# Reordered prologue: weight-load pacing, first layer-norm tiles, Q/K projections and the first window's softmax

A Trainium2 kernel in raw Bass for eight cores, reviewed for correctness before it was run.

## The reference

~~~python
import numpy as np
import jax
import jax.numpy as jnp
def _softmax(x, axis=-1):
    return jax.nn.softmax(x, axis=axis)
def _gelu(x):
    return jax.nn.gelu(x, approximate=True)
def _silu(x):
    return jax.nn.silu(x)
def _sigmoid(x):
    return jax.nn.sigmoid(x)
def _layernorm(x, axis=-1, eps=1e-5):
    m = jnp.mean(x, axis=axis, keepdims=True)
    v = jnp.var(x, axis=axis, keepdims=True)
    return (x - m) / jnp.sqrt(v + eps)
def _scatter_add(tgt, idx, src, axis=0):
    return tgt.at[idx].add(src)
def _segment_sum(src, seg, n):
    return jax.ops.segment_sum(src, seg, n)
kernel_name = 'mk_prb_d1_jaxref_1024_a4d800'
def setup_inputs(seed: int = 0):
    np.random.seed(seed)
    _w = jnp.asarray
    def _L0_attn_setup():
        import jax, jax.numpy as jnp
        import numpy as np
        B, S, H = (2, 8192, 1024)
        NUM_HEADS = 16
        HEAD_DIM = H // NUM_HEADS
        KERNEL = 7
        DILATION = 1
        SCALE = 1.0 / np.sqrt(HEAD_DIM)
        key = jax.random.key(seed)
        ks = jax.random.split(key, 9)
        init = 0.02
        return {'hidden_states': jax.random.normal(ks[0], (B, S, H), dtype=jnp.float32), 'w_q': jax.random.normal(ks[1], (H, H), dtype=jnp.float32) * init, 'b_q': jnp.zeros((H,), dtype=jnp.float32), 'w_k': jax.random.normal(ks[2], (H, H), dtype=jnp.float32) * init, 'b_k': jnp.zeros((H,), dtype=jnp.float32), 'w_v': jax.random.normal(ks[3], (H, H), dtype=jnp.float32) * init, 'b_v': jnp.zeros((H,), dtype=jnp.float32), 'w_o': jax.random.normal(ks[4], (H, H), dtype=jnp.float32) * init, 'b_o': jnp.zeros((H,), dtype=jnp.float32)}
    _L0_attn_in = _L0_attn_setup()
    def _L0_ffn_setup():
        import jax, jax.numpy as jnp
        import numpy as np
        EPS = 1e-05
        @jax.custom_vjp
        def ste_quantize(w):
            scale = jnp.maximum(jnp.mean(jnp.abs(w)), EPS)
            return jnp.clip(jnp.round(w / scale), -1.0, 1.0)
        def _ste_fwd(w):
            return (ste_quantize(w), None)
        def _ste_bwd(_, g):
            return (g,)
        ste_quantize.defvjp(_ste_fwd, _ste_bwd)
        key = jax.random.key(seed)
        k1, k2 = jax.random.split(key)
        x = jax.random.normal(k1, (8, 8192, 1024), dtype=jnp.float32)
        weight = jax.random.normal(k2, (1024, 1024), dtype=jnp.float32) * 0.02
        return {'x': x, 'weight': weight}
    _L0_ffn_in = _L0_ffn_setup()
    _d = {
        "L0_attn_hidden_states": _L0_attn_in["hidden_states"],
        "L0_attn_w_q": _L0_attn_in["w_q"],
        "L0_attn_b_q": _L0_attn_in["b_q"],
        "L0_attn_w_k": _L0_attn_in["w_k"],
        "L0_attn_b_k": _L0_attn_in["b_k"],
        "L0_attn_w_v": _L0_attn_in["w_v"],
        "L0_attn_b_v": _L0_attn_in["b_v"],
        "L0_attn_w_o": _L0_attn_in["w_o"],
        "L0_attn_b_o": _L0_attn_in["b_o"],
        "L0_ffn_weight": _L0_ffn_in["weight"],
    }
    _x0 = _d["L0_attn_hidden_states"]
    _d["L0_attn_hidden_states"] = jax.random.normal(jax.random.fold_in(jax.random.key(seed), 1), (2, 16384, 1024), dtype=_x0.dtype)
    del _x0
    return _d
def reference(L0_attn_hidden_states, L0_attn_w_q, L0_attn_b_q, L0_attn_w_k, L0_attn_b_k, L0_attn_w_v, L0_attn_b_v, L0_attn_w_o, L0_attn_b_o, L0_ffn_weight):
    def _L0_attn_ref(hidden_states, w_q, b_q, w_k, b_k, w_v, b_v, w_o, b_o):
        import jax, jax.numpy as jnp
        import numpy as np
        B, S, H = (2, 8192, 1024)
        NUM_HEADS = 16
        HEAD_DIM = H // NUM_HEADS
        KERNEL = 7
        DILATION = 1
        SCALE = 1.0 / np.sqrt(HEAD_DIM)
        b, s, h = hidden_states.shape
        q = hidden_states @ w_q + b_q
        k = hidden_states @ w_k + b_k
        v = hidden_states @ w_v + b_v
        q = q.reshape(b, s, NUM_HEADS, HEAD_DIM).transpose(0, 2, 1, 3)
        k = k.reshape(b, s, NUM_HEADS, HEAD_DIM).transpose(0, 2, 1, 3)
        v = v.reshape(b, s, NUM_HEADS, HEAD_DIM).transpose(0, 2, 1, 3)
        offsets = (jnp.arange(KERNEL) - KERNEL // 2) * DILATION
        idx = jnp.arange(s)[:, None] + offsets[None, :]
        valid = (idx >= 0) & (idx < s)
        idx_c = jnp.clip(idx, 0, s - 1)
        k_win = k[:, :, idx_c, :]
        v_win = v[:, :, idx_c, :]
        scores = jnp.einsum('bhsd,bhskd->bhsk', q, k_win) * SCALE
        scores = jnp.where(valid[None, None], scores, -jnp.inf)
        attn = jax.nn.softmax(scores, axis=-1)
        out = jnp.einsum('bhsk,bhskd->bhsd', attn, v_win)
        out = out.transpose(0, 2, 1, 3).reshape(b, s, h)
        return out @ w_o + b_o
    def _L0_ffn_ref(x, weight):
        import jax, jax.numpy as jnp
        import numpy as np
        EPS = 1e-05
        @jax.custom_vjp
        def ste_quantize(w):
            scale = jnp.maximum(jnp.mean(jnp.abs(w)), EPS)
            return jnp.clip(jnp.round(w / scale), -1.0, 1.0)
        def _ste_fwd(w):
            return (ste_quantize(w), None)
        def _ste_bwd(_, g):
            return (g,)
        ste_quantize.defvjp(_ste_fwd, _ste_bwd)
        w_ternary = ste_quantize(weight)
        scale = jnp.maximum(jnp.mean(jnp.abs(weight)), EPS)
        return jnp.einsum('bsi,oi->bso', x, w_ternary * scale)
    x = L0_attn_hidden_states
    xn = _layernorm(x, axis=-1)
    x = x + _L0_attn_ref(xn, L0_attn_w_q, L0_attn_b_q, L0_attn_w_k, L0_attn_b_k, L0_attn_w_v, L0_attn_b_v, L0_attn_w_o, L0_attn_b_o) + _L0_ffn_ref(xn, L0_ffn_weight)
    return x
~~~

## The kernel before

This version passed the check below.

~~~python
import contextlib
import ml_dtypes
import numpy as np
import concourse.bass as bass
import concourse.mybir as mybir
from concourse.bass_utils import run_bass_kernel_spmd
F32 = mybir.dt.float32
BF16 = mybir.dt.bfloat16
AF = mybir.ActivationFunctionType
ALU = mybir.AluOpType
AX = mybir.AxisListType
H = 1024
NH = 16
NC = 8
OWN = 4096
TQ = 122
KW = 128
NW = 34
BW = 4
NB = (NW + BW - 1) // BW
BQ = BW * TQ
BK = BQ + KW - TQ
NL = 33
NO = OWN // KW
RT = 5
RC = RT * KW
AR = 2 * KW
ROWS = NL * KW
NEG = -1.0e30
def nwin(b):
    return min(BW, NW - BW * b)
def own_rows(i):
    return min(TQ, OWN - TQ * i)
def first_tile(b):
    return BQ * b // KW
def last_tile(b):
    return (TQ * (BW * b + nwin(b)) + KW - TQ - 1) // KW
def out_block(t):
    return min(b for b in range(NB) if first_tile(b) <= t and t + 1 <= last_tile(b))
def out_step(t):
    return (KW * t + KW - 1) // TQ
class Queues:
    def __init__(self):
        self.items = {e: [] for e in ("sync", "gpsimd", "tensor", "vector", "scalar")}
        self.count = {}
        self.point = {}
        self.seen = {e: {} for e in self.items}
    def do(self, eng, f, key=None):
        sem = None
        if key is not None:
            sem = eng
            self.count[sem] = self.count.get(sem, 0) + 1
            self.point[key] = (sem, self.count[sem])
        self.items[eng].append((f, sem, 1))
    def dma(self, eng, slot, f, key):
        self.count[slot] = self.count.get(slot, 0) + 16
        self.point[key] = (slot, self.count[slot])
        self.items[eng].append((f, slot, 16))
    def need(self, eng, *keys):
        for key in keys:
            sem, value = self.point[key]
            if self.seen[eng].get(sem, 0) < value:
                self.seen[eng][sem] = value
                self.items[eng].append((None, sem, value))
def build_program():
    nc = bass.Bass("TRN2", target_bir_lowering=False)
    x_h = nc.dram_tensor("x", [ROWS, H], F32, kind="ExternalInput").ap()
    w_h = {n: nc.dram_tensor(n, [H, H], F32, kind="ExternalInput").ap()
           for n in ("wq", "wk", "wv", "wo", "wft")}
    bias_h = nc.dram_tensor("bias", [128, 24], F32, kind="ExternalInput").ap()
    bo_h = nc.dram_tensor("bo", [128, H], F32, kind="ExternalInput").ap()
    id_h = nc.dram_tensor("idm", [128, 128], BF16, kind="ExternalInput").ap()
    mk_h = nc.dram_tensor("mk", [128, 3 * KW], F32, kind="ExternalInput").ap()
    out_h = nc.dram_tensor("out", [OWN, H], F32, kind="ExternalOutput").ap()
    q = Queues()
    NX, NR, NP = 3, 4, 3
    tile_of = {out_step(t): t for t in range(NO)}
    slots = (["cm", "cb", "ci", "bo"] + [f"{n}{k}" for n in ("wq", "wk", "wv", "wo") for k in range(2)] + [f"x{k}" for k in range(5)] + [f"r{k}" for k in range(NR)]
             + [f"o{k}" for k in range(NR)] + [f"t{k}{j}" for k in range(3) for j in range(RT)] + [f"te{k}" for k in range(2)]
             + [f"f{k}" for k in range(8)])
    with contextlib.ExitStack() as st:
        def sb(name, cols, dt):
            return st.enter_context(nc.sbuf_tensor(name, [128, cols], dt))
        def ps(name, cols=1024, dt=F32):
            return st.enter_context(nc.psum_tensor(name, [128, cols], dt))
        w_b = {n: sb(n + "_b", 8 * H, BF16) for n in ("wq", "wk", "wv", "wo", "wft")}
        xnt = [sb(f"xnt{k}", 8 * RC, BF16) for k in range(3)]
        qt = [sb(f"qt{k}", 8 * BQ + 8, BF16) for k in range(2)]
        kt = [sb(f"kt{k}", 8 * BK, BF16) for k in range(2)]
        v_sb = [sb(f"v{k}", H, BF16) for k in range(2)]
        x_sb = [sb(f"x{k}", H, F32) for k in range(NX)]
        xn = [sb(f"xn{k}", H, BF16) for k in range(2)]
        sm = [sb(f"sm{k}", 8 * KW, F32) for k in range(2)]
        en = [sb(f"en{k}", 8 * KW, BF16) for k in range(2)]
        et2 = sb("et", 2 * H, BF16)
        et = [et2[:, H * k:H * k + H] for k in range(2)]
        idm = sb("idm_sb", 128, BF16)
        att = sb("att", 8 * AR, BF16)
        xr = [sb(f"xr{k}", H, F32) for k in range(NR)]
        brow = sb("brow", H, F32)
        mk = sb("mk_sb", 3 * KW, F32)
        bias = sb("bias_sb", 24, F32)
        bq8 = sb("bq8", 8, F32)
        bvb = sb("bvb", 8 * 128, BF16)
        ones = sb("ones", 128, F32)
        cst = sb("cst", 4, F32)
        bst = [sb(f"bst{k}", 12, F32) for k in range(2)]
        mv = [sb(f"mv{k}", 4, F32) for k in range(2)]
        nmx = [sb(f"nmx{k}", 8, F32) for k in range(2)]
        den = [sb(f"den{k}", 8, F32) for k in range(2)]
        rec = [sb(f"rec{k}", 8, F32) for k in range(2)]
        wab = sb("wab", 16, F32)
        p_p, p_s, p_f = ps("p_p", 512 * NP), ps("p_s"), ps("p_f")
        p_a = ps("p_a", 512)
        p_t = [p_a[:, :].bitcast(BF16), p_f[:, 0:512].bitcast(BF16)]
        wf32 = ([xr[k][:, :] for k in range(NR)]
                + [xnt[2][:, 2 * H * k:2 * H * k + 2 * H].bitcast(F32) for k in range(2)]
                + [et2[:, :].bitcast(F32), att[:, :].bitcast(F32)])
        sems = {n: st.enter_context(nc.semaphore("s_" + n))
                for n in ["sync", "gpsimd", "tensor", "vector", "scalar"] + slots}
        block = st.enter_context(nc.Block())
        def rows_of(b, c, row, n):
            lo = c * RC + row - KW * first_tile(b)
            return xnt[b % 3][:, lo:lo + n]
        def weight_load(n, half, parts=(0, 1)):
            cols = slice(512 * half, 512 * half + 512)
            for k in parts:
                q.dma("gpsimd", f"{n}{half}", lambda e, k=k: e.dma_start(
                    w_b[n][:, 4 * k * H:(4 * k + 4) * H].rearrange("p (c n) -> p c n", c=4, n=H)[:, :, cols],
                    w_h[n][512 * k:512 * k + 512, cols].rearrange("(c p) n -> p c n", c=4, p=128)),
                    ("w", n, half))
        def constant_load():
            q.dma("sync", "cb", lambda e: e.dma_start(bias[:, :], bias_h[:, :]), "bias")
            q.dma("sync", "cm", lambda e: e.dma_start(mk[:, :], mk_h[:, :]), "mk")
        def consts():
            q.do("vector", lambda e: e.memset(ones[:, :], 1.0))
            q.do("vector", lambda e: e.memset(cst[:, 0:1], 1e-5))
            for k in range(2):
                q.do("vector", lambda e, k=k: e.memset(en[k][:, :], 0.0), "en0")
            for k in range(2):
                q.do("vector", lambda e, k=k: e.memset(qt[k][:, 8 * BQ:8 * BQ + 8], 0.0), "qt0")
            q.do("vector", lambda e: e.memset(cst[:, 1:2], -0.5), "cst")
        def bias_forms():
            q.need("vector", "bias")
            q.do("vector", lambda e: e.tensor_scalar_mul(bq8[:, :], bias[:, 0:8], 0.125), "bq8")
            q.do("vector", lambda e: e.tensor_copy(
                bvb[:, :].rearrange("p (c n) -> p c n", c=8, n=128),
                bias[:, 16:24][:, :, None].broadcast_to([128, 8, 128])), "bvb")
        def x_at(r):
            return {3: sm[0], 4: sm[1]}.get(r, x_sb[r % NX])
        def x_load(r):
            if r >= 5:
                q.need("sync", ("xn", {6: 0, 7: 1}.get(r, r - NX)))
            q.dma("sync", f"x{r % 5}", lambda e: e.dma_start(
                x_at(r)[:, :], x_h[KW * r:KW * r + KW, :]), ("x", r))
        def stats(r):
            xs, bs, m = x_at(r), bst[r % 2], mv[r % 2]
            q.need("vector", ("x", r), "cst")
            for k in range(2):
                q.do("vector", lambda e, k=k: e.bn_stats(
                    bs[:, 6 * k:6 * k + 6], xs[:, 512 * k:512 * k + 512]), ("bst", r, k))
            q.need("vector", ("bst", r, 1))
            if r >= 2:
                q.need("vector", ("xn", r - 2))
            q.do("vector", lambda e: e.bn_aggr(m[:, 0:2], bs[:, 0:12]), ("mv", r))
        def rstd(r):
            m = mv[r % 2]
            q.need("scalar", ("mv", r))
            q.do("scalar", lambda e: e.activation(
                m[:, 2:3], m[:, 1:2], AF.Ln, bias=cst[:, 0:1]), ("ln", r))
            q.need("scalar", ("ln", r))
            q.do("scalar", lambda e: e.activation(
                m[:, 3:4], m[:, 2:3], AF.Exp, scale=cst[:, 1:2]), ("rstd", r))
        def normalise(r):
            xs, m, xo = x_at(r), mv[r % 2], xn[r % 2]
            q.need("vector", ("rstd", r))
            if r >= 2:
                q.need("vector", *xn_read[r - 2])
            q.do("vector", lambda e: e.tensor_scalar(
                xo[:, :], xs[:, :], m[:, 0:1], m[:, 3:4], ALU.subtract, ALU.mult), ("xn", r))
        xn_read = {r: [] for r in range(NL)}
        def region_free(eng, b):
            if b == 2:
                q.need(eng, ("ternk", 4), ("ternk", 5))
            if b >= 3:
                t = max(t for t in range(NO) if out_block(t) == b - 3)
                q.need(eng, ("f", t), ("v", BW * (b - 3) + BW - 1), ("qk", b - 3))
        def region_at(b, r):
            lo = KW * (r - first_tile(b))
            return xnt[b % 3][:, :].rearrange("p (c n) -> p c n", c=8, n=RC)[:, :, lo:lo + KW]
        def xn_by_dma(b, r):
            q.need("sync", ("xn", r))
            region_free("sync", b)
            q.dma("sync", f"t{b % 3}{r - first_tile(b)}", lambda e: e.dma_start_transpose(region_at(b, r), xn[r % 2][:, :]),
                  ("xnt", b, r))
            xn_read[r].append(("xnt", b, r))
        t_last = {}
        def xn_by_pe(r, *blocks):
            q.need("tensor", ("xn", r), "idm")
            if r >= 2:
                q.need("tensor", t_last[r - 2])
            for c in range(8):
                q.do("tensor", lambda e, c=c: e.transpose(
                    p_t[r % 2][:, KW * c:KW * c + KW], xn[r % 2][:, 128 * c:128 * c + 128], idm[:, :]),
                    ("txn", r) if c == 7 else None)
            xn_read[r].append(("txn", r))
            for b in blocks:
                q.need("scalar", ("txn", r))
                q.do("scalar", lambda e, b=b: e.copy(
                    region_at(b, r), p_t[r % 2].rearrange("p (c n) -> p c n", c=8, n=KW)), ("xnt", b, r))
                t_last[r] = ("xnt", b, r)
        jobs = [0]
        def next_bank():
            n = jobs[0]
            jobs[0] += 1
            if n >= NP:
                q.need("tensor", ("pev", n - NP))
            return n, p_p[:, 512 * (n % NP):512 * (n % NP) + 512]
        def tiles_of(b):
            return range(first_tile(b), last_tile(b) + 1)
        def q_job(b, c):
            n, bank = next_bank()
            m = TQ * nwin(b)
            q.need("tensor", ("w", "wq", c // 4), *[("xnt", b, r) for r in tiles_of(b)])
            for k in range(8):
                q.do("tensor", lambda e, k=k: e.matmul(
                    bank[:, 0:m],
                    w_b["wq"][:, k * H + 128 * c:k * H + 128 * c + 128],
                    rows_of(b, k, BQ * b + 3, m),
                    start=(k == 0), stop=(k == 7)), ("pj", n) if k == 7 else None)
            q.need("scalar", ("pj", n), "bq8")
            if b >= 2:
                q.need("scalar", ("s", BW * (b - 2) + BW - 1, 1))
            q.do("scalar", lambda e: e.activation(
                qt[b % 2][:, c * BQ:c * BQ + m], bank[:, 0:m], AF.Identity,
                bias=bq8[:, c:c + 1], scale=0.125), ("pev", n))
            q.point[("q", b, c)] = q.point[("pev", n)]
        def k_job(b, c, by="vector"):
            n, bank = next_bank()
            m = TQ * nwin(b) + KW - TQ
            q.need("tensor", ("w", "wk", c // 4), *[("xnt", b, r) for r in tiles_of(b)])
            for k in range(8):
                q.do("tensor", lambda e, k=k: e.matmul(
                    bank[:, 0:m],
                    w_b["wk"][:, k * H + 128 * c:k * H + 128 * c + 128],
                    rows_of(b, k, BQ * b, m),
                    start=(k == 0), stop=(k == 7)), ("pj", n) if k == 7 else None)
            q.point[("qk", b)] = q.point[("pj", n)]
            q.need(by, ("pj", n), "bias")
            if b >= 2:
                q.need(by, ("s", BW * (b - 2) + BW - 1, 1))
            to = kt[b % 2][:, c * BK:c * BK + m]
            if by == "vector":
                q.do("vector", lambda e: e.tensor_scalar(
                    to, bank[:, 0:m], bias[:, 8 + c:9 + c], None, ALU.add), ("pev", n))
            else:
                q.do("scalar", lambda e: e.activation(
                    to, bank[:, 0:m], AF.Identity, bias=bias[:, 8 + c:9 + c]), ("pev", n))
            q.point[("k", b, c)] = q.point[("pev", n)]
        v_open = {}
        def v_job(i, jh):
            b, w = divmod(i, BW)
            n, bank = next_bank()
            q.need("tensor", ("w", "wv", jh), *[("xnt", b, r) for r in tiles_of(b)])
            for k in range(8):
                q.do("tensor", lambda e, k=k: e.matmul(
                    bank, rows_of(b, k, TQ * i, KW),
                    w_b["wv"][:, k * H + 512 * jh:k * H + 512 * jh + 512],
                    start=(k == 0), stop=(k == 7)), ("pj", n) if k == 7 else None)
            if jh == 1:
                q.point[("v", i)] = q.point[("pj", n)]
            v_open[(i, jh)] = (n, bank)
        def v_evict(i, jh):
            n, bank = v_open.pop((i, jh))
            q.need("scalar", ("pj", n))
            if i >= 2:
                q.need("scalar", ("av", i - 2, 1))
            q.do("scalar", lambda e: e.copy(v_sb[i % 2][:, 512 * jh:512 * jh + 512], bank), ("pev", n))
            q.point[("vsb", i, jh)] = q.point[("pev", n)]
        def scores(i, hf):
            b, w = divmod(i, BW)
            q.need("tensor", "qt0")
            for c in range(4 * hf, 4 * hf + 4):
                q.need("tensor", ("q", b, min(c + 1, 7)), ("k", b, c))
            if i >= 1 or hf:
                q.need("tensor", ("sadd", i, 0) if hf else ("sadd", i - 1, 1))
            for c in range(4 * hf, 4 * hf + 4):
                for par in range(2):
                    col = 512 * par + KW * (c % 4)
                    rows = slice(64 * par, 64 * par + 64)
                    q.do("tensor", lambda e, c=c, col=col, rows=rows: e.matmul(
                        p_s[:, col:col + KW],
                        qt[b % 2][rows, c * BQ + w * TQ:c * BQ + w * TQ + KW],
                        kt[b % 2][rows, c * BK + w * TQ:c * BK + w * TQ + KW],
                        start=True, stop=True),
                        ("s", i, hf) if (c % 4 == 3 and par == 1) else None)
        def heads(t, n=TQ):
            return t[0:n, :].rearrange("p (h n) -> p h n", h=8, n=KW)
        def mask_max(i, hf):
            mt = 0 if i == 0 else (2 if i == NW - 1 else 1)
            q.need("vector", ("s", i, hf), "mk")
            if i >= 1:
                q.need("vector", ("en", i - 1, hf))
            q.do("vector", lambda e: e.tensor_tensor(
                heads(sm[hf]), heads(p_s),
                mk[0:TQ, KW * mt:KW * mt + KW][:, None, :].broadcast_to([TQ, 8, KW]),
                ALU.add), ("sadd", i, hf))
            q.need("vector", ("sadd", i, hf))
            if i >= 1:
                q.need("vector", ("exp", i - 1, hf))
            q.do("vector", lambda e: e.tensor_reduce(
                nmx[hf][0:TQ, :], heads(sm[hf]), AX.X, ALU.max, negate=True), ("nmx", i, hf))
        def exps(i, hf, of=range(8)):
            q.need("scalar", ("nmx", i, hf))
            if i >= 1:
                q.need("scalar", ("rec", i - 1, hf))
            for h in of:
                q.do("scalar", lambda e, h=h: e.activation(
                    sm[hf][0:TQ, KW * h:KW * h + KW], sm[hf][0:TQ, KW * h:KW * h + KW], AF.Exp,
                    bias=nmx[hf][0:TQ, h:h + 1], accum_out=den[hf][0:TQ, h:h + 1]),
                    ("exp", i, hf) if h == 7 else None)
        def weights(i, hf):
            q.need("vector", ("exp", i, hf))
            q.do("vector", lambda e: e.reciprocal(rec[hf][0:TQ, :], den[hf][0:TQ, :]), ("rec", i, hf))
            q.need("vector", ("rec", i, hf))
            if i >= 1:
                q.need("vector", ("et", i - 1, hf))
            else:
                q.need("vector", "en0")
            q.do("vector", lambda e: e.tensor_tensor(
                heads(en[hf]), heads(sm[hf]),
                rec[hf][0:TQ, :][:, :, None].broadcast_to([TQ, 8, KW]), ALU.mult), ("en", i, hf))
        def e_transpose(i, hf):
            q.need("sync", ("en", i, hf), ("av", i - 1, hf) if i >= 1 else ("ternk", 6))
            q.dma("sync", f"te{hf}", lambda e: e.dma_start_transpose(
                et[hf].rearrange("p (h n) -> p h n", h=8, n=KW), en[hf][:, :]), ("et", i, hf))
        def att_v(i, hf):
            q.need("tensor", ("et", i, hf), ("vsb", i, hf))
            if i >= 1 or hf:
                q.need("tensor", ("att", i, 0) if hf else ("att", i - 1, 1))
            for c in range(4):
                for par in range(2):
                    col, h = TQ * c, 4 * par + c
                    q.do("tensor", lambda e, c=4 * hf + c, par=par, col=col, h=h: e.matmul(
                        p_a[64 * par:64 * par + 64, col:col + TQ],
                        v_sb[i % 2][:, 128 * c + 64 * par:128 * c + 64 * par + 64],
                        et[hf][:, KW * h:KW * h + TQ],
                        start=True, stop=True), ("av", i, hf) if (c == 3 and par == 1) else None)
        def att_evict(i, hf):
            n = own_rows(i)
            q.need("scalar", ("av", i, hf))
            if i == 0:
                q.need("scalar", ("ternk", 7))
            if TQ * i + n > AR:
                q.need("scalar", ("o", (TQ * i + n - 1 - AR) // KW))
            done = 0
            while done < n:
                at = (TQ * i + done) % AR
                m = min(n - done, AR - at)
                q.do("scalar", lambda e, done=done, at=at, m=m: e.activation(
                    att[:, :].rearrange("p (c n) -> p c n", c=8, n=AR)[:, 4 * hf:4 * hf + 4, at:at + m],
                    p_a[:, 0:4 * TQ].rearrange("p (c n) -> p c n", c=4, n=TQ)[:, :, done:done + m],
                    AF.Copy, scale=wab[:, 13:14]), ("att", i, hf))
                done += m
        def p_out(t):
            return p_s if t == NO - 1 else p_f
        def f_proj(t):
            b = out_block(t)
            acc = p_out(t)
            q.need("tensor", "wft", *[("xnt", b, r) for r in (t, t + 1)])
            if t == NO - 1:
                q.need("tensor", ("sadd", NW - 1, 1))
            elif t >= 1:
                q.need("tensor", ("out", t - 1))
            for k in range(8):
                for jh in range(2):
                    q.do("tensor", lambda e, k=k, jh=jh: e.matmul(
                        acc[:, 512 * jh:512 * jh + 512], rows_of(b, k, KW * t + 3, KW),
                        w_b["wft"][:, k * H + 512 * jh:k * H + 512 * jh + 512],
                        start=(k == 0), stop=False), ("f", t) if (k == 7 and jh == 1) else None)
        def o_proj(t):
            i = out_step(t)
            acc = p_out(t)
            q.need("tensor", ("w", "wo", 0), ("w", "wo", 1), ("att", i, 0))
            order = [(k, jh) for k in range(8) for jh in range(2)]
            if t == NO - 1:
                order = [(k, jh) for kh in range(2) for jh in range(2) for k in range(4 * kh, 4 * kh + 4)]
            for k, jh in order:
                if (k, jh) == (4, 0):
                    q.need("tensor", ("att", i, 1))
                lo = k * AR + KW * t % AR
                q.do("tensor", lambda e, k=k, jh=jh, lo=lo: e.matmul(
                    acc[:, 512 * jh:512 * jh + 512], att[:, lo:lo + KW],
                    w_b["wo"][:, k * H + 512 * jh:k * H + 512 * jh + 512],
                    start=False, stop=(k == 7)), ("oh", t, jh) if k == 7 else None)
            q.point[("o", t)] = q.point[("oh", t, 1)]
        def xr_load(t):
            q.need("sync", ("st", t - NR) if t >= NR else ("ternk", t))
            q.dma("sync", f"r{t % NR}", lambda e: e.dma_start(
                xr[t % NR][:, :], x_h[3 + KW * t:3 + KW * t + KW, :]), ("xr", t))
        def xr_bias(t):
            q.need("gpsimd", ("xr", t), "brow")
            q.do("gpsimd", lambda e: e.tensor_tensor(
                xr[t % NR][:, :], xr[t % NR][:, :], brow[:, :], ALU.add), ("xrb", t))
        def out_add(t):
            q.need("vector", ("o", t), ("xrb", t))
            q.do("vector", lambda e: e.scalar_tensor_tensor(
                xr[t % NR][:, :], p_f[:, :], wab[:, 12:13], xr[t % NR][:, :], ALU.mult, ALU.add),
                ("out", t))
        def store(t):
            q.need("sync", ("out", t))
            q.dma("sync", f"o{t % NR}", lambda e: e.dma_start(
                out_h[KW * t:KW * t + KW, :], xr[t % NR][:, :]), ("st", t))
        def wf_load(k):
            q.dma("sync", f"f{k}", lambda e: e.dma_start(
                wf32[k], w_h["wft"][128 * k:128 * k + 128, :]), ("wf", k))
        def wf_abs(k, by):
            q.need(by, ("wf", k))
            if by == "vector":
                q.do("vector", lambda e: e.tensor_reduce(
                    wab[:, k:k + 1], wf32[k], AX.X, ALU.add, apply_absolute_value=True), ("wabs", k))
            else:
                q.do("scalar", lambda e: e.activation(
                    w_b["wft"][:, k * H:(k + 1) * H], wf32[k], AF.Abs, accum_out=wab[:, k:k + 1]),
                    ("wabs", k))
        def wf_scale():
            q.need("vector", *[("wabs", k) for k in range(8)])
            q.do("vector", lambda e: e.tensor_reduce(
                wab[:, 8:9], wab[:, 0:8], AX.X, ALU.add), "wsum")
            q.need("tensor", "wsum", t_last[7])
            q.do("tensor", lambda e: e.matmul(
                p_f[:, 0:1], ones[:, :], wab[:, 8:9], start=True, stop=True), "wtot")
            q.need("vector", "wtot")
            q.do("vector", lambda e: e.tensor_scalar(
                wab[:, 9:10], p_f[:, 0:1], 1.0 / (H * H), 1e-5, ALU.mult, ALU.max), "wscale")
            q.need("vector", "wscale")
            q.do("vector", lambda e: e.tensor_scalar_mul(wab[:, 12:13], wab[:, 9:10], -1.0), "wneg")
            q.need("vector", "wneg")
            q.do("vector", lambda e: e.reciprocal(wab[:, 13:14], wab[:, 12:13]))
            q.do("vector", lambda e: e.tensor_scalar_mul(wab[:, 10:11], wab[:, 9:10], 0.5))
            q.do("vector", lambda e: e.tensor_scalar_mul(wab[:, 11:12], wab[:, 9:10], -0.5), "wthr")
        def wf_tern(j, k):
            up = w_b["wft"][:, k * H:(k + 1) * H]
            dn = brow[:, 512 * (j % 2):512 * (j % 2) + 512].bitcast(BF16)
            q.need("vector", "wthr")
            if j >= 2:
                q.need("vector", ("tern", j - 2))
            q.do("vector", lambda e: e.tensor_scalar(
                dn, wf32[k], wab[:, 10:11], None, ALU.is_gt), ("wup", k))
            q.need("vector", ("wup", k))
            q.do("vector", lambda e: e.scalar_tensor_tensor(
                up, wf32[k], wab[:, 11:12], dn, ALU.is_lt, ALU.subtract), ("tern", j))
            q.point["wft"] = q.point[("ternk", k)] = q.point[("tern", j)]
        def bias_half(jh):
            n, bank = next_bank()
            q.need("tensor", ("w", "wo", jh), "bvb")
            for k in range(8):
                q.do("tensor", lambda e, k=k: e.matmul(
                    bank, bvb[:, 128 * k:128 * k + 128],
                    w_b["wo"][:, k * H + 512 * jh:k * H + 512 * jh + 512],
                    start=(k == 0), stop=(k == 7)), ("pj", n) if k == 7 else None)
            q.need("vector", ("pj", n), "bo")
            q.do("vector", lambda e: e.tensor_tensor(
                brow[:, 512 * jh:512 * jh + 512], bank, brow[:, 512 * jh:512 * jh + 512],
                ALU.add), ("pev", n))
            q.point["brow"] = q.point[("pev", n)]
        def bias_row():
            bias_half(0)
            bias_half(1)
        x_load(0)
        q.dma("sync", "ci", lambda e: e.dma_start(idm[:, :], id_h[:, :]), "idm")
        for r in (1, 2, 3):
            x_load(r)
        constant_load()
        q.need("gpsimd", ("x", 1))
        weight_load("wq", 0, (0,))
        q.need("gpsimd", ("x", 2))
        weight_load("wq", 0, (1,))
        q.need("sync", ("w", "wq", 0))
        x_load(4)
        consts()
        stats(0)
        rstd(0)
        for r in range(1, 4):
            stats(r)
            normalise(r - 1)
            rstd(r)
            xn_by_pe(r - 1, 0)
        bias_forms()
        normalise(3)
        for r in (5, 6, 7):
            x_load(r)
        q.need("gpsimd", ("x", 6))
        weight_load("wq", 1)
        weight_load("wk", 0)
        weight_load("wk", 1)
        xn_by_pe(3, 0, 1)
        for c in range(4):
            q_job(0, c)
            if c >= 1:
                stats(3 + c)
                rstd(3 + c)
                normalise(3 + c)
            if c >= 2:
                xn_by_pe(2 + c, 1)
        stats(7)
        rstd(7)
        normalise(7)
        xn_by_pe(6, 1)
        xn_by_pe(7, 1)
        q.need("sync", ("w", "wk", 0))
        for k in range(8):
            wf_load(k)
        q.need("gpsimd", ("wf", 5))
        weight_load("wv", 0)
        weight_load("wv", 1)
        weight_load("wo", 0)
        weight_load("wo", 1)
        for r in range(8, 8 + NX):
            x_load(r)
        for k in range(8):
            wf_abs(k, "vector")
        terns = list(enumerate((6, 7, 4, 5, 0, 1, 2, 3)))
        def some_terns(lo, hi):
            for j, k in terns[lo:hi]:
                wf_tern(j, k)
        for b, c in ([(1, c) for c in range(4)] + [(0, c) for c in range(4, 8)]
                     + [(1, c) for c in range(4, 8)]):
            q_job(b, c)
        for c in range(8):
            k_job(0, c, "scalar")
        scores(0, 0)
        mask_max(0, 0)
        k_job(1, 0, "scalar")
        k_job(1, 1, "scalar")
        wf_scale()
        some_terns(0, 2)
        scores(0, 1)
        mask_max(0, 1)
        some_terns(2, 4)
        for c in range(2, 8):
            k_job(1, c, "scalar")
            exps(0, (c - 2) // 3, ((0, 1), (2, 3, 4), (5, 6, 7))[(c - 2) % 3])
            if c == 5:
                weights(0, 0)
                some_terns(4, 6)
        v_job(0, 0)
        v_evict(0, 0)
        v_job(0, 1)
        v_evict(0, 1)
        weights(0, 1)
        e_transpose(0, 0)
        e_transpose(0, 1)
        def stats_of_step(s):
            b = 2 + s // BW
            r = first_tile(b) + 1 + s % BW if b < NB else NL
            return r if b < NB and r <= last_tile(b) else None
        def layer_norm_step(s):
            b, r = 2 + s // BW, stats_of_step(s)
            if r is not None:
                if s == 0:
                    stats(r)
                    rstd(r)
                normalise(r)
                if s % BW == 0:
                    xn_by_dma(b, r - 1)
                xn_by_dma(b, r)
                if r + NX < NL:
                    x_load(r + NX)
        def output_step(s):
            before = tile_of.get(s - 1)
            if before is not None:
                out_add(before)
                store(before)
        for s in range(NW):
            b, w = divmod(s, BW)
            n = s + 1
            t = tile_of.get(s)
            after = stats_of_step(s + 1)
            qk = b >= 1 and b + 1 < NB
            if qk or n == NW:
                output_step(s)
                layer_norm_step(s)
            if qk:
                for c in (2 * w, 2 * w + 1):
                    q_job(b + 1, c)
                    k_job(b + 1, c)
            if n < NW:
                scores(n, 0)
                mask_max(n, 0)
                v_job(n, 0)
                v_evict(n, 0)
                if qk:
                    exps(n, 0)
                v_job(n, 1)
                v_evict(n, 1)
                if not qk:
                    output_step(s)
                scores(n, 1)
                mask_max(n, 1)
                if not qk:
                    layer_norm_step(s)
            if t is not None and t + 2 < NO and t >= 1:
                xr_load(t + 2)
            if t is not None and t >= 1:
                xr_bias(t)
            if after is not None:
                stats(after)
            if qk and n < NW:
                weights(n, 0)
            att_v(s, 0)
            att_evict(s, 0)
            if not qk and n < NW:
                exps(n, 0)
                weights(n, 0)
            if n < NW:
                e_transpose(n, 0)
            if t is not None:
                f_proj(t)
            if s == 0:
                some_terns(6, 8)
            if n < NW:
                exps(n, 1, range(4))
            att_v(s, 1)
            att_evict(s, 1)
            if n < NW:
                exps(n, 1, range(4, 8))
            if after is not None:
                rstd(after)
            if n < NW:
                weights(n, 1)
                e_transpose(n, 1)
            if s == 0:
                q.need("sync", "wft")
                q.dma("sync", "bo", lambda e: e.dma_start(brow[:, :], bo_h[:, :]), "bo")
                for k in range(3):
                    xr_load(k)
            if t == 0:
                bias_row()
                xr_bias(0)
            if t is not None:
                o_proj(t)
        t = NO - 1
        for jh in range(2):
            cols = slice(512 * jh, 512 * jh + 512)
            q.need("vector", ("oh", t, jh), ("xrb", t))
            q.do("vector", lambda e, cols=cols: e.scalar_tensor_tensor(
                xr[t % NR][:, cols], p_out(t)[:, cols], wab[:, 12:13], xr[t % NR][:, cols],
                ALU.mult, ALU.add), ("outh", jh))
            q.need("sync", ("outh", jh))
            q.dma("sync", f"o{t % NR}", lambda e, cols=cols: e.dma_start(
                out_h[KW * t:KW * t + KW, cols], xr[t % NR][:, cols]), ("st", t))
        for t in range(NO - NR, NO):
            q.need("sync", ("st", t))
        def run(e, items):
            for f, sem, n in items:
                if f is None:
                    e.wait_ge(sems[sem], n)
                elif sem is None:
                    f(e)
                else:
                    f(e).then_inc(sems[sem], n)
        @block.sync
        def _(e):
            run(e, q.items["sync"])
        @block.gpsimd
        def _(e):
            run(e, q.items["gpsimd"])
        @block.tensor
        def _(e):
            run(e, q.items["tensor"])
        @block.vector
        def _(e):
            run(e, q.items["vector"])
        @block.scalar
        def _(e):
            run(e, q.items["scalar"])
    return nc
def make_masks(core):
    t = np.arange(128)[:, None]
    j = np.arange(KW)[None, :]
    band = (j >= t) & (j <= t + 6)
    m = np.stack([band, band, band])
    half = NC // 2
    if core % half == 0:
        m[0][:, :3] = False
    if core % half == half - 1:
        m[2][:, OWN + 3 - TQ * (NW - 1):] = False
    add = np.where(m, np.float32(0.0), np.float32(NEG)).astype(np.float32)
    return np.ascontiguousarray(add.transpose(1, 0, 2).reshape(128, 3 * KW))
def kernel(L0_attn_hidden_states, L0_attn_w_q, L0_attn_b_q, L0_attn_w_k, L0_attn_b_k,
           L0_attn_w_v, L0_attn_b_v, L0_attn_w_o, L0_attn_b_o, L0_ffn_weight):
    x = np.ascontiguousarray(np.asarray(L0_attn_hidden_states, dtype=np.float32).reshape(-1, H))
    n_tok = x.shape[0]
    assert n_tok == NC * OWN
    xp = np.concatenate([np.zeros((3, H), np.float32), x,
                         np.zeros((ROWS - OWN - 3, H), np.float32)], axis=0)
    def vec(b):
        return np.asarray(b, np.float32).reshape(8, 128).T
    shared = {
        "wq": np.ascontiguousarray(L0_attn_w_q, dtype=np.float32),
        "wk": np.ascontiguousarray(L0_attn_w_k, dtype=np.float32),
        "wv": np.ascontiguousarray(L0_attn_w_v, dtype=np.float32),
        "wo": np.ascontiguousarray(L0_attn_w_o, dtype=np.float32),
        "wft": np.ascontiguousarray(np.asarray(L0_ffn_weight, np.float32).T),
        "bias": np.ascontiguousarray(np.concatenate(
            [vec(L0_attn_b_q), vec(L0_attn_b_k), vec(L0_attn_b_v)], axis=1)),
        "bo": np.ascontiguousarray(np.broadcast_to(
            np.asarray(L0_attn_b_o, np.float32).reshape(1, H), (128, H))),
    }
    nc = build_program()
    in_maps = []
    for c in range(NC):
        in_maps.append({**shared, "idm": np.eye(128).astype(ml_dtypes.bfloat16), "x": np.ascontiguousarray(xp[c * OWN:c * OWN + ROWS]),
                        "mk": make_masks(c)})
    res = run_bass_kernel_spmd(nc, in_maps, core_ids=list(range(NC)))
    out = np.concatenate([r["out"] for r in res.results], axis=0)
    return out.reshape(2, n_tok // 2, H).astype(np.float32)
~~~

## The change

The change shortens the start-up phase before the steady window loop. Weight halves are issued earlier and paced against the x loads. All of block 0's Q projections run as one dense stretch, with statistics for tiles 4 to 7 computed beside them, followed by their PE transposes and block 1's Q jobs. K projections, the first scores and the exps are interleaved so that both halves of window 0 are ready sooner, and tile 8's statistics move out of step 0.

~~~diff
--- before.py
+++ after.py
@@ -471,13 +471,14 @@
         q.dma("sync", "ci", lambda e: e.dma_start(idm[:, :], id_h[:, :]), "idm")
         for r in (1, 2, 3):
             x_load(r)
         constant_load()
-        q.need("gpsimd", ("x", 1))
-        weight_load("wq", 0, (0,))
-        q.need("gpsimd", ("x", 2))
-        weight_load("wq", 0, (1,))
-        q.need("sync", ("w", "wq", 0))
+        q.need("gpsimd", ("x", 0))
+        weight_load("wq", 0)
+        weight_load("wq", 1, (0,))
+        q.point["wq1a"] = q.point[("w", "wq", 1)]
+        weight_load("wq", 1, (1,))
+        q.need("sync", "wq1a")
         x_load(4)
         consts()
         stats(0)
         rstd(0)
@@ -487,69 +488,71 @@
             rstd(r)
             xn_by_pe(r - 1, 0)
         bias_forms()
         normalise(3)
+        xn_by_pe(3, 0, 1)
         for r in (5, 6, 7):
             x_load(r)
-        q.need("gpsimd", ("x", 6))
-        weight_load("wq", 1)
-        weight_load("wk", 0)
+        q.need("gpsimd", ("x", 5))
+        weight_load("wk", 0, (0,))
+        q.point["wk0a"] = q.point[("w", "wk", 0)]
+        weight_load("wk", 0, (1,))
         weight_load("wk", 1)
-        xn_by_pe(3, 0, 1)
-        for c in range(4):
-            q_job(0, c)
-            if c >= 1:
-                stats(3 + c)
-                rstd(3 + c)
-                normalise(3 + c)
-            if c >= 2:
-                xn_by_pe(2 + c, 1)
-        stats(7)
-        rstd(7)
-        normalise(7)
-        xn_by_pe(6, 1)
-        xn_by_pe(7, 1)
-        q.need("sync", ("w", "wk", 0))
+        q.need("sync", "wk0a")
         for k in range(8):
             wf_load(k)
         q.need("gpsimd", ("wf", 5))
         weight_load("wv", 0)
         weight_load("wv", 1)
         weight_load("wo", 0)
         weight_load("wo", 1)
+        for c in range(8):
+            q_job(0, c)
+            if c >= 4:
+                stats(c)
+                rstd(c)
+                if c >= 5:
+                    normalise(c - 1)
+        normalise(7)
         for r in range(8, 8 + NX):
             x_load(r)
+        for r in range(4, 8):
+            xn_by_pe(r, 1)
+        for c in range(8):
+            q_job(1, c)
         for k in range(8):
             wf_abs(k, "vector")
+        stats(8)
+        rstd(8)
+        for c in range(4):
+            k_job(0, c, "scalar")
+        scores(0, 0)
+        mask_max(0, 0)
+        for c in range(4):
+            k_job(1, c, "scalar")
+            if c >= 1:
+                exps(0, 0, ((0, 1), (2, 3, 4), (5, 6, 7))[c - 1])
+        for c in range(4, 8):
+            k_job(0, c, "scalar")
+        scores(0, 1)
+        mask_max(0, 1)
+        k_job(1, 4, "scalar")
+        wf_scale()
         terns = list(enumerate((6, 7, 4, 5, 0, 1, 2, 3)))
         def some_terns(lo, hi):
             for j, k in terns[lo:hi]:
                 wf_tern(j, k)
-        for b, c in ([(1, c) for c in range(4)] + [(0, c) for c in range(4, 8)]
-                     + [(1, c) for c in range(4, 8)]):
-            q_job(b, c)
-        for c in range(8):
-            k_job(0, c, "scalar")
-        scores(0, 0)
-        mask_max(0, 0)
-        k_job(1, 0, "scalar")
-        k_job(1, 1, "scalar")
-        wf_scale()
-        some_terns(0, 2)
-        scores(0, 1)
-        mask_max(0, 1)
-        some_terns(2, 4)
-        for c in range(2, 8):
+        weights(0, 0)
+        some_terns(0, 4)
+        for c in range(5, 8):
             k_job(1, c, "scalar")
-            exps(0, (c - 2) // 3, ((0, 1), (2, 3, 4), (5, 6, 7))[(c - 2) % 3])
-            if c == 5:
-                weights(0, 0)
-                some_terns(4, 6)
+            exps(0, 1, ((0, 1), (2, 3, 4), (5, 6, 7))[c - 5])
+        weights(0, 1)
+        some_terns(4, 6)
         v_job(0, 0)
         v_evict(0, 0)
         v_job(0, 1)
         v_evict(0, 1)
-        weights(0, 1)
         e_transpose(0, 0)
         e_transpose(0, 1)
         def stats_of_step(s):
             b = 2 + s // BW
@@ -557,11 +560,8 @@
             return r if b < NB and r <= last_tile(b) else None
         def layer_norm_step(s):
             b, r = 2 + s // BW, stats_of_step(s)
             if r is not None:
-                if s == 0:
-                    stats(r)
-                    rstd(r)
                 normalise(r)
                 if s % BW == 0:
                     xn_by_dma(b, r - 1)
                 xn_by_dma(b, r)
~~~

## The check

The check is the build for the chip, then a run in the instruction-level simulator with its race detector on. The run must end, and the outputs must be finite and agree with the reference within bounds. The ways it can end:

A. it passes
B. a data race: two accesses to the same memory (SBUF, PSUM or DRAM) that nothing orders, a PSUM bank conflict among them
C. a semaphore race: a wait that different increments can meet, or an increment or clear that is not ordered with a wait and can change what the wait sees
D. deadlock or hang: instructions wait on each other for ever, whether the build finds the cycle, the simulator stops, or the run times out
E. NaN or inf turns up in an output or on the way
F. wrong values: finite, but they differ from the reference by more than the check allows
G. a read of memory that was never written or still holds another tile's data, or an access out of bounds
H. the build refuses the kernel: no space, an operand or instruction that the hardware rules do not allow, or a check of the builder such as low-precision accumulation
I. the chip stops the program with an error

## The review, before the run

**Weight semaphores (early in the run).** `weight_load("wq", 1, (0,))` adds 16 to `wq1`. `q.point["wq1a"]` records (wq1, 16). Then `weight_load("wq", 1, (1,))` adds another 16 on the same semaphore, with no wait between the two. `q.need("sync", "wq1a")` therefore waits for `wq1 >= 16` with two unordered DMAs in flight. Either part, or a mix of their per-engine increments, can meet it. The Trainium skill, "DMA: Bandwidth & Descriptors", says exactly this of two in-flight DMAs sharing a semaphore, and asks for one semaphore per in-flight slot.

`wk0a` repeats the pattern on `wk0`. The old code waited on a weight semaphore only at its full 32. All its other DMA slots are waited on before they are incremented again, except `o3` for the last tile, whose two stores are waited for only at their total. These two waits only pace sync, and the matmuls still wait for 32, so no data depends on them. A detector that looks at semaphores can still object.

**`xn` double buffer.** There are two buffers, `xn[r % 2]`. `normalise(r)` protects reuse with `q.need("vector", *xn_read[r - 2])`, and that list is read when the call is traced.
- `normalise(4)` sees `xn_read[2]` and `normalise(5)` sees `xn_read[3]`. Both are filled.
- `normalise(6)`, traced at c = 7, reads `xn_read[4]`, which is still `[]`. `xn_by_pe(4, 1)` is traced only after the loop, in `for r in range(4, 8)`. No wait is emitted.
- `normalise(7)` has the same gap with `xn_read[5]`.

Vector therefore overwrites `xn[0]` with tile 6 while nothing orders that write against tile 4's transposes. PE reaches those transposes only after `q_job(0, 7)`. Their wait on `("xn", 4)` is a lower bound on vector's counter and does not hold off tile 6. Scalar's `rstd(6)` follows the eviction of job 6, which says nothing about transposes later in PE order. This is a real write-after-read race. Without a detector, tiles 4 and 5 would probably carry data from tiles 6 and 7. It occurs later in the run than the `wq1` wait.

**Closed suspicions**
- x buffers: x5/x6/x7 wait on xn 2/0/1, and x8/x9/x10 wait on xn 5/6/7. These match `x_sb[r % 3]`.
- x0 semaphore: gpsimd waits at 16, and x5 is issued after sync's `wq1` wait. The wait at 32 precedes `wk0`, hence x10.
- `mv`/`bst`: `stats(6)` needs xn 4, traced at c = 5. `stats(7)` needs xn 5, and `stats(8)` needs xn 6. All keys exist.
- `stats(8)` replaces the s = 0 call. `first_tile(2) + 1` is 8, and x8 is loaded before it.
- `sm[0]` and `sm[1]` as x tiles 3 and 4: both `mask_max` calls wait on `("s", 0, hf)`, and PE issues those scores after its waits on `("xn", 3)` and `("xn", 4)`, so `normalise(3)` and `normalise(4)` are complete by then.
- Scores: half 0 needs q 0..4 and k 0..3; half 1 needs k 4..7 and `sadd(0, 0)`. All are produced earlier.
- `p_p` rotation: every job from n = 3 waits for `("pev", n - 3)`, including the mixed K order.
- `p_f`: `wf_scale` waits on `t_last[7]`, so the odd transposes have been evicted.
- `et2`, `att` and `xnt[2]` as weight scratch remain guarded by the `ternk` waits. `some_terns` covers 0–4, 4–6 and 6–8.
- Deadlock: sync waits on weights that gpsimd issues after x0 or x5, both earlier on sync. No cycle was found.
- Shapes, dtypes and SBUF space are unchanged.

**Least trust:** the alias waits `wq1a`/`wk0a`, which come first in time, and then the unguarded `normalise(6)` and `normalise(7)`. A pass would need both to go unnoticed and the timing to favour tile 4. The main uncertainty is whether the detector treats two DMAs from one gpsimd queue as ordered. If it does, the `xn` race is the first report.

Chances: A 2%, B 44%, C 47%, D 1%, E 1%, F 3%, G 1%, H 1%, I 0%.

Forecast: C

## The result

The version failed with a semaphore race.

~~~text
SemaphoreRace: SP (I-53) waits for semaphore $110 s_wq1 >= 16, which can be met by Pool (I-492) (incremented it to 16) and also by Pool (I-493) (incremented it to 32): on hardware the wait may pass after either.
~~~

## The repair

A later version passed the same check. Against the failing version:

~~~diff
--- before.py
+++ after.py
@@ -75,7 +75,7 @@
     q = Queues()
     NX, NR, NP = 3, 4, 3
     tile_of = {out_step(t): t for t in range(NO)}
-    slots = (["cm", "cb", "ci", "bo"] + [f"{n}{k}" for n in ("wq", "wk", "wv", "wo") for k in range(2)] + [f"x{k}" for k in range(5)] + [f"r{k}" for k in range(NR)]
+    slots = (["cm", "cb", "ci", "bo"] + [f"{n}{k}{j}" for n in ("wq", "wk", "wv", "wo") for k in range(2) for j in range(2)] + [f"x{k}" for k in range(5)] + [f"r{k}" for k in range(NR)]
              + [f"o{k}" for k in range(NR)] + [f"t{k}{j}" for k in range(3) for j in range(RT)] + [f"te{k}" for k in range(2)]
              + [f"f{k}" for k in range(8)])
     with contextlib.ExitStack() as st:
@@ -125,10 +125,12 @@
         def weight_load(n, half, parts=(0, 1)):
             cols = slice(512 * half, 512 * half + 512)
             for k in parts:
-                q.dma("gpsimd", f"{n}{half}", lambda e, k=k: e.dma_start(
+                q.dma("gpsimd", f"{n}{half}{k}", lambda e, k=k: e.dma_start(
                     w_b[n][:, 4 * k * H:(4 * k + 4) * H].rearrange("p (c n) -> p c n", c=4, n=H)[:, :, cols],
                     w_h[n][512 * k:512 * k + 512, cols].rearrange("(c p) n -> p c n", c=4, p=128)),
-                    ("w", n, half))
+                    ("w", n, half, k))
+        def weight(n, half):
+            return [("w", n, half, k) for k in range(2)]
         def constant_load():
             q.dma("sync", "cb", lambda e: e.dma_start(bias[:, :], bias_h[:, :]), "bias")
             q.dma("sync", "cm", lambda e: e.dma_start(mk[:, :], mk_h[:, :]), "mk")
@@ -221,7 +223,7 @@
         def q_job(b, c):
             n, bank = next_bank()
             m = TQ * nwin(b)
-            q.need("tensor", ("w", "wq", c // 4), *[("xnt", b, r) for r in tiles_of(b)])
+            q.need("tensor", *weight("wq", c // 4), *[("xnt", b, r) for r in tiles_of(b)])
             for k in range(8):
                 q.do("tensor", lambda e, k=k: e.matmul(
                     bank[:, 0:m],
@@ -238,7 +240,7 @@
         def k_job(b, c, by="vector"):
             n, bank = next_bank()
             m = TQ * nwin(b) + KW - TQ
-            q.need("tensor", ("w", "wk", c // 4), *[("xnt", b, r) for r in tiles_of(b)])
+            q.need("tensor", *weight("wk", c // 4), *[("xnt", b, r) for r in tiles_of(b)])
             for k in range(8):
                 q.do("tensor", lambda e, k=k: e.matmul(
                     bank[:, 0:m],
@@ -261,7 +263,7 @@
         def v_job(i, jh):
             b, w = divmod(i, BW)
             n, bank = next_bank()
-            q.need("tensor", ("w", "wv", jh), *[("xnt", b, r) for r in tiles_of(b)])
+            q.need("tensor", *weight("wv", jh), *[("xnt", b, r) for r in tiles_of(b)])
             for k in range(8):
                 q.do("tensor", lambda e, k=k: e.matmul(
                     bank, rows_of(b, k, TQ * i, KW),
@@ -381,7 +383,7 @@
         def o_proj(t):
             i = out_step(t)
             acc = p_out(t)
-            q.need("tensor", ("w", "wo", 0), ("w", "wo", 1), ("att", i, 0))
+            q.need("tensor", *weight("wo", 0), *weight("wo", 1), ("att", i, 0))
             order = [(k, jh) for k in range(8) for jh in range(2)]
             if t == NO - 1:
                 order = [(k, jh) for kh in range(2) for jh in range(2) for k in range(4 * kh, 4 * kh + 4)]
@@ -453,7 +455,7 @@
             q.point["wft"] = q.point[("ternk", k)] = q.point[("tern", j)]
         def bias_half(jh):
             n, bank = next_bank()
-            q.need("tensor", ("w", "wo", jh), "bvb")
+            q.need("tensor", *weight("wo", jh), "bvb")
             for k in range(8):
                 q.do("tensor", lambda e, k=k: e.matmul(
                     bank, bvb[:, 128 * k:128 * k + 128],
@@ -474,10 +476,8 @@
         constant_load()
         q.need("gpsimd", ("x", 0))
         weight_load("wq", 0)
-        weight_load("wq", 1, (0,))
-        q.point["wq1a"] = q.point[("w", "wq", 1)]
-        weight_load("wq", 1, (1,))
-        q.need("sync", "wq1a")
+        weight_load("wq", 1)
+        q.need("sync", ("w", "wq", 1, 0))
         x_load(4)
         consts()
         stats(0)
@@ -493,11 +493,9 @@
         for r in (5, 6, 7):
             x_load(r)
         q.need("gpsimd", ("x", 5))
-        weight_load("wk", 0, (0,))
-        q.point["wk0a"] = q.point[("w", "wk", 0)]
-        weight_load("wk", 0, (1,))
+        weight_load("wk", 0)
         weight_load("wk", 1)
-        q.need("sync", "wk0a")
+        q.need("sync", ("w", "wk", 0, 0))
         for k in range(8):
             wf_load(k)
         q.need("gpsimd", ("wf", 5))
@@ -512,11 +510,13 @@
                 rstd(c)
                 if c >= 5:
                     normalise(c - 1)
+                if c >= 6:
+                    xn_by_pe(c - 2, 1)
         normalise(7)
         for r in range(8, 8 + NX):
             x_load(r)
-        for r in range(4, 8):
-            xn_by_pe(r, 1)
+        xn_by_pe(6, 1)
+        xn_by_pe(7, 1)
         for c in range(8):
             q_job(1, c)
         for k in range(8):
~~~

## Which parts matter

Each of these was run through the same check:

- only the part of the repair at lines 515 to 519 (from `normalise(7)`) of the failing version: failed with a semaphore race, as before
- the repair without its part at lines 515 to 519 (from `normalise(7)`) of the failing version: failed with a data race ("RaceCondition: Single-core race (core 0) / WRITE(xn0) without proper synchronization with prior op READ(xn0) which is PE instruction #97, but this WRITE is only synchronized with PE instructions through #88. / Prior Instruction I-690 :  PE Matmult out=[dt.bfloat16@p_a_set:[[1024, 128], [1, 128]]] in=[dt.bfloat16@idm_sb_set:[[128, 128], [1, 128]], dt.bfloat16@xn0_set:[[1024, 128], [1, 128]]] start_tensor_calc=True stop_tensor_calc=True is_transpose=True tile_size=(128, 128) tile_position=(0, 0) ")

## Why

**The fault.** Both parts of the second half of `wq` count on one semaphore. `weight_load("wq", 1, (0,))` adds 16 to `wq1`, and `q.point["wq1a"] = q.point[("w", "wq", 1)]` records (wq1, 16). `weight_load("wq", 1, (1,))` then adds another 16, with no wait between the two on gpsimd. `q.need("sync", "wq1a")` becomes a wait for `wq1 >= 16`.

That is the wait the tool names: `s_wq1 >= 16`, which one Pool DMA raises to 16 and the next to 32. Nothing makes the second DMA start after SP's wait has passed. The value 16 therefore does not identify the first part. The second part can supply it, or the two parts can supply it between them.

The version before loaded this half as a pair too, but no one waited for its first 16. Its matmuls waited for 32, and its two sync waits on `wq0` and `wk0` were also at 32. The fault is the wait at an intermediate count, not the pair of DMAs on one semaphore. `wk0a` has the same shape on `wk0`; the message printed does not mention it.

**The repair.** The slot names become `f"{n}{half}{k}"`, and the `slots` list gains the second index. Each part then has its own semaphore, incremented once, to 16. `q.need("sync", ("w", "wq", 1, 0))` can be met by that one DMA only, and `("w", "wk", 0, 0)` likewise. This cures the ambiguity.

`weight(n, half)` and its uses in `q_job`, `k_job`, `v_job`, `o_proj` and `bias_half` follow from the new names, because a consumer now waits for both parts. The `wv` and `wo` halves, and `wq0`, had no wait at 16 and were not at fault.

**The other part of the repair.** `xn_by_pe(c - 2, 1)` inside the loop removes a second, independent fault. The runs of parts separate the two. With only this part, the semaphore race remains. With everything else and without it, the check reports a data race on `xn0`.

The count fits that report. PE issues 8 transposes for each of tiles 0 to 3, which makes 32, then eight Q jobs of 8 matmuls, which brings it to 96. Instruction #97 is the first transpose of tile 4. #88 is the end of `q_job(0, 6)`, whose eviction precedes `rstd(6)` on scalar.

When `normalise(6)` is traced, `xn_read[4]` is still empty, so vector's write of tile 6 is ordered only through #88. In the repair, `xn_by_pe(4, 1)` is traced at c = 6, before `normalise(6)`, and `xn_by_pe(5, 1)` at c = 7, before `normalise(7)`.

**Not settled.** No run shows `wk0a` reported by itself. Waiting on sync for the full 32 instead of splitting the semaphores would also remove the ambiguous value, but it would pace the loads differently (not run).

## On a chip

The ambiguity is real on hardware: the skill page "DMA: Bandwidth & Descriptors" says that increments of two DMAs in flight on one semaphore can together fill a count meant for the first. By the code, no data depends on this wait: it holds back `x_load(4)` and what follows on sync, while the matmuls wait for 32, so an early pass should change timing and not values (not run). The separate `xn` race could corrupt tiles 4 and 5 on a chip; this rests on the code and the checker's report, not on a chip run.

## The review in hindsight

The forecast was right, and the deciding step was the count: "`q.need("sync", "wq1a")` therefore waits for `wq1 >= 16` with two unordered DMAs in flight". The comparison with the old waits at the full 32 showed why the earlier version had passed with the same paired loads.

The review also found the second fault, and the run without the `xn` part confirmed it for `xn[0]`; the message printed does not mention `xn[1]`. Its remark that `rstd(6)` follows the eviction of job 6 matches the tool's "only synchronized with PE instructions through #88".

The split of 47 to 44 reflected one open question: whether the detector would treat two DMAs from one gpsimd queue as ordered. The tool's message shows that it lets either DMA's increment meet the wait. The skill page the review cited had already said that DMAs on one queue are not ordered in completion, which could have carried more weight.

## What to carry to other kernels

When a change adds a wait for the first of several DMAs that share a semaphore, write down every increment that can be in flight at that wait. Where the wait asks for less than the total of all of them and the issuing engine has no wait between the DMAs, one cure is to give each DMA its own semaphore, another to issue the next DMA after the wait has passed; the same queue does not order their completions. When a reuse guard is a list filled as the program is traced, check that every reader has been traced before the next writer takes its copy, since an empty list emits no wait and no error.
